# A change to a kernel

A Trainium2 kernel in raw Bass. Each change is traced through the code before it is run; then its result is given, and at the end why.

## The inputs

From the reference program:

~~~python
kernel_name = 'mk_adj_ffn_d1_adj_r2_b4e8ac'
~~~

The reference program's inputs, by name, type and shape:

~~~text
x: float32 [128, 64, 128]
adj: float32 [128, 64, 64]
L0_gnn_W_rel: float32 [128, 128]
L0_gnn_b_rel: float32 [128]
L0_gnn_W_root: float32 [128, 128]
L0_gnn_ln_gamma: float32 [128]
L0_gnn_ln_beta: float32 [128]
L0_ffn_Wg: float32 [8, 128]
L0_ffn_bg: float32 [8]
L0_ffn_W1: float32 [8, 512, 128]
L0_ffn_b1: float32 [8, 512]
L0_ffn_W2: float32 [8, 128, 512]
L0_ffn_b2: float32 [8, 128]
~~~

## The kernel

This version passes the check below. Parts that the changes do not touch are left out, as marked.

~~~python
import concourse.bass as bass
import concourse.mybir as mybir
from contextlib import ExitStack
F32 = mybir.dt.float32
F16 = mybir.dt.float16
I32 = mybir.dt.int32
ACT = mybir.ActivationFunctionType
ALU = mybir.AluOpType
AXX = mybir.AxisListType.X
P = 128
E = 8
HID = 512
C = HID // P
TILES = 64
GT = 4
GW = GT * P
NQ = TILES // GT
GS = (8, 16, 16, 16, 8)
G = len(GS)
LONE = E - 1
T0 = [sum(GS[:g]) for g in range(G + 1)]
Q0 = [t // GT for t in T0]
NB = [s + (LONE + 1) // 2 for s in GS]
P0 = [sum(NB[:g]) for g in range(G + 1)]
NP = P0[G]
TM = max(GS)
NU = [2 * s + LONE for s in GS]
NX = [s + LONE for s in GS]
X0 = [sum(NX[:g]) for g in range(G + 1)]
NXM = max(NX)
BW = 2 * P
CW = 2 * BW
CH = [(g, p, min(2, P0[g + 1] - p)) for g in range(G) for p in range(P0[g], P0[g + 1], 2)]
C0 = [[c[0] for c in CH].index(g) for g in range(G)] + [len(CH)]
CB = [next(i for i, c in enumerate(CH) if c[1] <= p < c[1] + c[2]) for p in range(NP)]
XR, YR = 4, 3
EPS = 1e-5
XS = 4.0
W1S = 32.0
W2S = 64.0
HS = XS * W1S
YS = HS * W2S
NEG = -3.0e38
K_ID, K_ONE, K_M, K_E, K_BREL, K_BG, K_DESC, K_GAM, K_BET, K_PLACE = 0, 128, 256, 384, 512, 640, 648, 656, 657, 658
SIZES = sorted(set(GS))
K_AT = {m: K_PLACE + sum(2 * (k + LONE) for k in SIZES if k < m) for m in SIZES}
K_END = K_PLACE + sum(2 * (k + LONE) for k in SIZES)
H_ID, H_NEG, H_NEG2, H_TRI, H_ONE, H_B2M, H_END = 0, 128, 256, 384, 512, 640, 768
START = {6: 4, 7: 6, 8: 8, 9: 10, 10: 14, 11: 17, 12: 20, 13: 23, 14: 34, 15: 38}
STATS = {2: 0, 3: 9, 4: 30}
ROUTE = {2: 15, 3: 29, 4: 44}
COMBINE = {0: 31, 1: 33, 2: 54, 3: 56, 4: 59, 5: 61, 6: 75, 7: 77, 8: 79, 9: 81}
def turns(n, j, ring):
    return len(range(j, n, ring))
def group_of(n, starts):
    return max(g for g in range(G) if starts[g] <= n)
def build(nc, x, adj, wgn, w1, w2, b1, b2, kf, kh, out):
    ctx = ExitStack()
    with ctx:
        def sb(name, shape, dt=F32):
            return ctx.enter_context(nc.sbuf_tensor(name, shape, dt))
        def pb(name, dt=F32):
            return ctx.enter_context(nc.psum_tensor(name, [P, 512], dt))
        def sem(name):
            return ctx.enter_context(nc.semaphore(name))
        rows = [nc.dram_tensor(f"rows{b}", [max(NU) * P, P], F32, kind="Internal").ap() for b in range(2)]
        yrows = [nc.dram_tensor(f"yrows{g}", [NU[g] * P, P], F32, kind="Internal").ap() for g in range(G)]
        KF = sb("KF", [P, K_END])
        KH = sb("KH", [P, H_END], F16)
        WGN = sb("WGN", [P, 2 * P + E])
        WF = sb("WF", [P, 2 * P + E])
        AF = sb("AF", [P, P])
        X = sb("X", [P, TILES * P])
        ADJ = sb("ADJ", [P, 4 * GW])
        YG = [sb("YG0", [P, 2 * TM * P]), sb("YG1", [P, 2 * TM * P])]
# ... lines 76 to 78 left out
        W2L = sb("W2L", [P, E * HID], F16)
        B2 = sb("B2", [P, E * P], F16)
        N4 = sb("N4", [P, 4 * GW])
        T4 = sb("T4", [P, 4 * GW])
        U4 = sb("U4", [P, 4 * GW])
        SCI, SHI = sb("SCI", [P, 2 * TILES]), sb("SHI", [P, 2 * TILES])
        SC1 = sb("SC1", [P, TILES])
        SCO, SHO = sb("SCO", [P, TILES]), sb("SHO", [P, TILES])
        STI, STO = sb("STI", [P, TM * 6]), sb("STO", [P, 2 * GT * 6])
        MEANI, MDIFI, VARI = sb("MEANI", [P, TM]), sb("MDIFI", [P, TM]), sb("VARI", [P, TM])
        MEANO, MDIFO, VARO = sb("MEANO", [P, 2 * GT]), sb("MDIFO", [P, 2 * GT]), sb("VARO", [P, 2 * GT])
        RAI, RTI = sb("RAI", [P, 2 * TM]), sb("RTI", [P, 2 * TM])
        RAO, RTO = sb("RAO", [P, 2 * GT]), sb("RTO", [P, 2 * GT])
        XHL = sb("XHL", [P, 2 * TM * 2 * P], F16)
        LG = sb("LG", [P, TILES * E])
        LG2 = sb("LG2", [P, TM * E])
        M1, M2, KM = sb("M1", [P, TM]), sb("M2", [P, TM]), sb("KM", [P, TM])
        EQ = sb("EQ", [P, TM * E])
        OH = sb("OH", [P, 2 * TM * E])
        DM, EX, DEN = sb("DM", [P, TM]), sb("EX", [P, TM]), sb("DEN", [P, TM])
        PR = sb("PR", [P, 2 * TILES])
        MK = sb("MK", [P, E * TM], F16)
        TOT, SC, POS = sb("TOT", [P, E * TM]), sb("SC", [P, E * TM]), sb("POS", [P, E * TM])
        CNT = sb("CNT", [P, E])
        CNI = sb("CNI", [P, E], I32)
        UPI, UPF, LNF = sb("UPI", [P, 2 * E], I32), sb("UPF", [P, 2 * E]), sb("LNF", [P, E])
        PEND, LEND = sb("PEND", [P, E]), sb("LEND", [P, E])
        PAT, SHF, FAR = sb("PAT", [P, E]), sb("SHF", [P, E]), sb("FAR", [P, E])
        SLF = sb("SLF", [P, 2 * TM])
        IDX = sb("IDX", [P, 2 * TILES], I32)
        BEF = sb("BEF", [1, NXM * E])
        BEP, BEL = sb("BEP", [1, NXM]), sb("BEL", [1, NXM])
        BEI = sb("BEI", [1, X0[G]], I32)
        IDLE = sb("IDLE", [P, 1])
        B1F, B1H, B1L = sb("B1F", [P, E * HID // P]), sb("B1H", [P, E * HID // P], F16), sb("B1L", [P, E * HID // P], F16)
        XT = sb("XT", [P, XR * 2 * CW], F16)
        YB = sb("YB", [P, YR * CW])
        HH = sb("HH", [P, 2 * C * BW], F16)
        HL = sb("HL", [P, 2 * C * BW], F16)
        B2F, BT = HL[:, :].bitcast(F32), HH[:, 0:E * P]
        ZW = max(NU) * P // 3
        ZERO = XT[:, 0:2 * ZW].bitcast(F32)
        PH = [pb(f"PH{k}") for k in range(4)]
        PY = pb("PY")
        PA, PB, PC = pb("PA"), pb("PB"), pb("PC")
        WB = 2 * [PA, PB, PH[0], PH[1]]
        def banks(n):
            if n >= Q0[2]:
                return PA, PB, PC
            a, b = ((PA, PB), PH[0:2], (PY, PH[3]), (PH[2], PC), (PA, PB), PH[0:2])[n]
            return a, b, b
        kf_in, wgn_in, kh_in = sem("kf_in"), sem("wgn_in"), sem("kh_in")
        x_in = [sem(f"x_in{g}") for g in range(G)]
        adj_zero, adj_in = sem("adj_zero"), [sem(f"adj_in{k}") for k in range(4)]
        w1_in, w2_in, b1_in, b2_in = sem("w1_in"), sem("w2_in"), sem("b1_in"), sem("b2_in")
        zero_made, zero_out = sem("zero_made"), [sem("zero_out0"), sem("zero_out1")]
        fold_made, fold_done, wf_made = sem("fold_made"), sem("fold_done"), sem("wf_made")
        w_done, whi_made, w_rest, wlo_made = sem("w_done"), sem("whi_made"), sem("w_rest"), sem("wlo_made")
        w2hi_made, w2lo_made = sem("w2hi_made"), sem("w2lo_made")
        b1hi_made, b1lo_made, b1_row = sem("b1hi_made"), sem("b1lo_made"), sem("b1_row")
        b2_zero, bt_made, b2_made = sem("b2_zero"), sem("bt_made"), sem("b2_made")
        dve_step, ones_made = sem("dve_step"), sem("ones_made")
        stats_made, sum_made = sem("stats_made"), sem("sum_made")
        h0_dve, h0_act, xn_dve, xn_act = sem("h0_dve"), sem("h0_act"), sem("xn_dve"), sem("xn_act")
        h0T_done, hT_made = sem("h0T_done"), sem("hT_made")
        u_done, u_made, conv_done, conv_read = sem("u_done"), sem("u_made"), sem("conv_done"), sem("conv_read")
        scale_made, xhi_made, xlo_made = sem("scale_made"), sem("xhi_made"), sem("xlo_made")
        xnT_done, xnT_made, score_done, score_made = sem("xnT_done"), sem("xnT_made"), sem("score_done"), sem("score_made")
        gap_made, ex_made, mask_made, rank_done = sem("gap_made"), sem("ex_made"), sem("mask_made"), sem("rank_done")
        rank_used, slots_made, experts_made = sem("rank_used"), sem("slots_made"), sem("experts_made")
        scattered = [sem(f"scattered{g}") for g in range(G)]
        xb_in = [sem(f"xb_in{j}") for j in range(XR)]
# ... lines 151 to 157 left out
        def quad(t, n):
            return t[:, n % 4 * GW:(n % 4 + 1) * GW]
        def tile(t, k):
            return t[:, k * P:(k + 1) * P]
        def by_dve(n):
            return n < Q0[2] and n % 2 == 0
        def wait_normalized(engine, n, dve_sem, act_sem):
            if by_dve(n):
                engine.wait_ge(dve_sem, n // 2 + 1)
            else:
                engine.wait_ge(act_sem, n + 1 - len([k for k in range(n) if by_dve(k)]))
        def hi_lo(n):
            g = group_of(n, Q0)
            t = g % 2 * TM + (n - Q0[g]) * GT
            v = XHL[:, t * 2 * P:(t + GT) * 2 * P].rearrange("p (t s d) -> p s t d", s=2, d=P)
            return v[:, 0], v[:, 1]
        def width(p):
            return P if p + 1 in P0 else BW
        def chunk_rows(ch):
            g, p, n = CH[ch]
            w = sum(width(q) for q in range(p, p + n))
            return g, slice((p - P0[g]) * BW, (p - P0[g]) * BW + w), w
        def layer(bank, p):
            return bank.rearrange("p (c r) -> p c r", r=BW)[:, :, 0:width(p)]
        @block.sync
        def _(sp):
            def load_adj(n):
                d = quad(ADJ, n).rearrange("p (t c) -> p t c", c=P)
                s = adj[:, n * GT * 64:(n + 1) * GT * 64].rearrange("p (t c) -> p t c", c=64)
                sp.dma_start(d[0:64, :, 0:64], s[0:64]).then_inc(adj_in[n % 4], 16)
                sp.dma_start(d[64:P, :, 64:P], s[64:P]).then_inc(adj_in[n % 4], 16)
            def load_x(g):
                a, b = T0[g] * P, T0[g + 1] * P
                sp.dma_start(X[:, a:b], x[:, a:b]).then_inc(x_in[g], 16)
            def load_rows(ch):
                g, r, w = chunk_rows(ch)
                if ch == C0[g]:
                    sp.wait_ge(scattered[g], 2 * GS[g] * 16)
                if ch >= XR:
                    sp.wait_ge(hb_done, CH[ch - XR][1] + CH[ch - XR][2])
                o = XT[:, ch % XR * 2 * CW:ch % XR * 2 * CW + 2 * w].rearrange("p (s r) -> p s r", s=2)
                sp.dma_start_transpose(o, rows[g % 2][r, :].bitcast(F16)).then_inc(xb_in[ch % XR], 16)
            def store_out(n):
                sp.wait_ge(combined, n + 1)
                sp.dma_start(out[:, n * GW:(n + 1) * GW], X[:, n * GW:(n + 1) * GW]).then_inc(out_done, 16)
            def zero_rows(b):
                sp.wait_ge(zero_made, 1)
                sp.dma_start(rows[b].rearrange("(p n b) d -> p n (b d)", p=P, n=3),
                             ZERO.unsqueeze(1).to_broadcast([P, 3, ZW])).then_inc(zero_out[b], 16)
            load_x(0)
            sp.dma_start(KF[:, :], kf[:, :]).then_inc(kf_in, 16)
            sp.dma_start(WGN[:, :], wgn[:, :]).then_inc(wgn_in, 16)
            sp.wait_ge(adj_zero, 1)
            load_adj(0)
            load_adj(1)
            load_x(1)
            sp.dma_start(KH[:, :], kh[:, :]).then_inc(kh_in, 16)
            sp.dma_start(YG[0][:, :], w1[:, :]).then_inc(w1_in, 16)
            sp.dma_start(B1F[:, :], b1[:, :]).then_inc(b1_in, 16)
            load_adj(2)
            load_adj(3)
            sp.dma_start(YG[1][:, :], w2[:, :]).then_inc(w2_in, 16)
            for r in (0, 32):
                sp.dma_start(B2F[r:r + 1, :], b2[:, :]).then_inc(b2_in, 16)
            zero_rows(0)
            for n in (4, 5):
                sp.wait_ge(conv_done, n - 3)
                load_adj(n)
            zero_rows(1)
            sp.wait_ge(b1hi_made, 1)
            sp.dma_start(W1H[P - 1:P, :], B1H[:, :]).then_inc(b1_row, 16)
            sp.wait_ge(b1lo_made, 1)
            sp.dma_start(W1L[P - 1:P, :], B1L[:, :]).then_inc(b1_row, 16)
            for g in range(2, G):
                load_x(g)
            for b in range(2):
                sp.wait_ge(zero_out[b], 16)
            for ch in range(len(CH)):
                load_rows(ch)
                for n, at in START.items():
                    if ch == CB[at] + 2:
                        sp.wait_ge(conv_done, n - 3)
                        load_adj(n)
                for n, at in COMBINE.items():
                    if ch == CB[at] + 6:
                        store_out(n)
            for n in range(NQ):
# ... lines 245 to 248 left out
        def _(pool):
            nc.gpsimd.memset(ADJ[:, :], 0.0).then_inc(adj_zero, 1)
            nc.gpsimd.memset(ZERO, 0.0).then_inc(zero_made, 1)
            nc.gpsimd.memset(B2[:, :], 0.0).then_inc(b2_zero, 1)
            def scatter(g):
                pool.wait_ge(slots_made, g + 1)
                pool.wait_ge(xlo_made, Q0[g + 1])
                pool.wait_ge(xhi_made, Q0[g + 1])
                pool.wait_ge(zero_out[g % 2], 16)
# ... lines 258 to 292 left out
        def _(dve):
            steps = [0]
            def step(ins):
                ins.then_inc(dve_step, 1)
                steps[0] += 1
            def settle():
                dve.wait_ge(dve_step, steps[0])
            def once(ins):
                step(ins)
                settle()
            def guess(a, r, t):
                once(nc.vector.tensor_scalar(t.bitcast(I32), a.bitcast(I32), 1, None, ALU.logical_shift_right))
                once(nc.vector.tensor_scalar(r.bitcast(I32), t.bitcast(I32), -1.0, float(0x5F3759DF), ALU.mult, ALU.add))
            def newton(a, r, t):
                once(nc.vector.tensor_tensor(t, r, r, ALU.mult))
                once(nc.vector.scalar_tensor_tensor(t, t, -0.5, a, ALU.mult, ALU.mult))
                once(nc.vector.scalar_tensor_tensor(r, t, 1.5, r, ALU.add, ALU.mult))
            def moments(st, mean2, mdif, var):
                half = st.rearrange("p (k s) -> p s k", s=6)
                nc.vector.tensor_tensor(mean2, half[:, 1], half[:, 4], ALU.add)
                nc.vector.tensor_tensor(var, half[:, 2], half[:, 5], ALU.add)
                once(nc.vector.tensor_tensor(mdif, half[:, 1], half[:, 4], ALU.subtract))
                once(nc.vector.tensor_tensor(mdif, mdif, mdif, ALU.mult))
                once(nc.vector.scalar_tensor_tensor(var, mdif, P / 4.0, var, ALU.mult, ALU.add))
            def stats_in(g, i):
                if i == 0:
                    dve.wait_ge(x_in[g], 16)
                for k in range(GT * i, GT * i + GT):
                    step(nc.vector.bn_stats(STI[:, 6 * k:6 * k + 6], tile(X, T0[g] + k)))
            def scales_in_first(g):
                n = GS[g]
                settle()
                moments(STI[:, 0:6 * n], MEANI[:, 0:n], MDIFI[:, 0:n], VARI[:, 0:n])
                nc.vector.tensor_scalar(RAI[:, 0:n], VARI[:, 0:n], 1.0 / P, EPS, ALU.mult, ALU.add)
                once(nc.vector.tensor_scalar(RAI[:, n:2 * n], VARI[:, 0:n], (1.0 + EPS) / P, EPS * EPS, ALU.mult, ALU.add))
                a, r, t = RAI[:, 0:2 * n], SCI[:, 2 * T0[g]:2 * T0[g] + 2 * n], RTI[:, 0:2 * n]
                guess(a, r, t)
                newton(a, r, t)
            def scales_in_last(g):
                n, at = GS[g], 2 * T0[g]
                a, r, t = RAI[:, 0:2 * n], SCI[:, at:at + 2 * n], RTI[:, 0:2 * n]
                newton(a, r, t)
                newton(a, r, t)
                nc.vector.tensor_scalar(SC1[:, T0[g]:T0[g] + n], SCI[:, at:at + n], 1.0, None, ALU.add)
                for k in range(2):
                    ins = nc.vector.scalar_tensor_tensor(SHI[:, at + k * n:at + (k + 1) * n], MEANI[:, 0:n], -0.5,
                                                         SCI[:, at + k * n:at + (k + 1) * n], ALU.mult, ALU.mult)
                ins.then_inc(stats_made, 1)
                dve.wait_ge(stats_made, g + 1)
            def norm_in(n):
                g = group_of(n, Q0)
                if n >= 4:
                    dve.wait_ge(xnT_done, n - 3)
                    dve.wait_ge(xhi_made, n - 3)
                for k in range(GT):
                    t = n * GT + k
                    at = 2 * T0[g] + GS[g] + t - T0[g]
                    ins = nc.vector.tensor_scalar(quad(N4, n)[:, k * P:k * P + P - 1], X[:, t * P:t * P + P - 1],
                                                  SCI[:, at:at + 1], SHI[:, at:at + 1], ALU.mult, ALU.add)
                ins.then_inc(h0_dve, 1)
            def residual(n):
                dve.wait_ge(conv_done, n + 1)
                dve.wait_ge(sum_made, n + 1)
                xv = X[:, n * GW:(n + 1) * GW]
                nc.vector.scalar_tensor_tensor(xv, banks(n)[0][:, :], 0.0, xv, ALU.max, ALU.add).then_inc(conv_read, 1)
                dve.wait_ge(conv_read, n + 1)
            def stats_out(n, i):
                for k in range(GT):
                    at = 6 * (GT * i + k)
                    step(nc.vector.bn_stats(STO[:, at:at + 6], tile(X, n * GT + k)))
            def scales_out_first(n, m):
                k = GT * m
                settle()
                moments(STO[:, 0:6 * k], MEANO[:, 0:k], MDIFO[:, 0:k], VARO[:, 0:k])
                once(nc.vector.tensor_scalar(RAO[:, 0:k], VARO[:, 0:k], 1.0 / P, EPS, ALU.mult, ALU.add))
                a, r, t = RAO[:, 0:k], SCO[:, n * GT:n * GT + k], RTO[:, 0:k]
                guess(a, r, t)
                newton(a, r, t)
            def scales_out_last(n, m):
                k = GT * m
                a, r, t = RAO[:, 0:k], SCO[:, n * GT:n * GT + k], RTO[:, 0:k]
                newton(a, r, t)
                newton(a, r, t)
                nc.vector.scalar_tensor_tensor(SHO[:, n * GT:n * GT + k], MEANO[:, 0:k], -0.5, r,
                                               ALU.mult, ALU.mult).then_inc(scale_made, m)
            def norm_out(n):
                dve.wait_ge(scale_made, n + 1)
                for k in range(GT):
                    t = n * GT + k
                    ins = nc.vector.tensor_scalar(quad(N4, n)[:, k * P:k * P + P - 1], X[:, t * P:t * P + P - 1],
                                                  SCO[:, t:t + 1], SHO[:, t:t + 1], ALU.mult, ALU.add)
                ins.then_inc(xn_dve, 1)
            def split_low(n):
                dve.wait_ge(xhi_made, n + 1)
                hi, lo = hi_lo(n)
                nc.vector.scalar_tensor_tensor(lo, quad(N4, n).rearrange("p (t d) -> p t d", d=P), XS, hi,
                                               ALU.mult, ALU.subtract).then_inc(xlo_made, 1)
            def scores(n):
                dve.wait_ge(score_done, n + 1)
                src = banks(n)[0] if n < Q0[2] else PC
                nc.vector.tensor_copy(LG[:, n * GT * E:(n + 1) * GT * E], src[:, 0:GT * E]).then_inc(score_made, 1)
            def te(ap):
                return ap.rearrange("p (t e) -> p t e", e=E)
            def one_hot(m, src, top, oh):
                desc = KF[:, K_DESC:K_DESC + E].unsqueeze(1).to_broadcast([P, m, E])
                eq, km = te(EQ[:, 0:m * E]), KM[:, 0:m]
                once(nc.vector.tensor_reduce(top, te(src), AXX, ALU.max))
                once(nc.vector.tensor_tensor(eq, te(src), top.unsqueeze(2).to_broadcast([P, m, E]), ALU.is_equal))
                once(nc.vector.tensor_tensor(eq, eq, desc, ALU.mult))
                once(nc.vector.tensor_reduce(km, eq, AXX, ALU.max))
                once(nc.vector.tensor_tensor(te(oh), eq, km.unsqueeze(2).to_broadcast([P, m, E]), ALU.is_equal))
            def hots(m):
                return OH[:, 0:m * E], OH[:, TM * E:TM * E + m * E]
            def route_first(g):
                m = GS[g]
                dve.wait_ge(score_made, Q0[g + 1])
                one_hot(m, LG[:, T0[g] * E:T0[g + 1] * E], M1[:, 0:m], hots(m)[0])
            def route_second(g):
                m = GS[g]
                o1, o2 = hots(m)
                once(nc.vector.scalar_tensor_tensor(LG2[:, 0:m * E], o1, NEG, LG[:, T0[g] * E:T0[g + 1] * E], ALU.mult, ALU.add))
                one_hot(m, LG2[:, 0:m * E], M2[:, 0:m], o2)
                nc.vector.tensor_tensor(MK[:, 0:m * E].rearrange("p (e t) -> p t e", t=m), te(o1), te(o2),
                                        ALU.add).then_inc(mask_made, 1)
                nc.vector.tensor_tensor(DM[:, 0:m], M2[:, 0:m], M1[:, 0:m], ALU.subtract).then_inc(gap_made, 1)
            def route_slots(g):
                m = GS[g]
                tot, sc, pos = TOT[:, 0:m * E], SC[:, 0:m * E], POS[:, 0:m * E]
                def et(ap):
                    return ap.rearrange("p (e t) -> p e t", t=m)
                dve.wait_ge(rank_done, g + 1)
                once(nc.vector.tensor_copy(tot, PC[:, E * m:2 * E * m]))
                step(nc.vector.tensor_tensor_scan(sc, KF[:, K_ONE:K_ONE + E * m], tot, 0.0, ALU.mult, ALU.add))
                once(nc.vector.tensor_reduce(CNT[:, :], et(tot), AXX, ALU.add))
                step(nc.vector.tensor_tensor(pos, sc, tot, ALU.subtract))
                once(nc.vector.tensor_scalar(CNI[:, :], CNT[:, :], float(P - 1), None, ALU.add))
                step(nc.vector.tensor_scalar(UPI[:, 0:E], CNI[:, :], 7, None, ALU.logical_shift_right))
                once(nc.vector.tensor_scalar(UPI[:, E:2 * E], CNI[:, :], 8, None, ALU.logical_shift_right))
                step(nc.vector.tensor_tensor(pos, pos, PC[:, 0:E * m], ALU.add))
                once(nc.vector.tensor_copy(UPF[:, :], UPI[:, :]))
                pairs = UPF[:, E:2 * E]
                step(nc.vector.tensor_tensor_scan(PEND[:, :], KF[:, K_ONE:K_ONE + E], pairs, 0.0, ALU.mult, ALU.add))
                once(nc.vector.scalar_tensor_tensor(LNF[:, :], pairs, -2.0, UPF[:, 0:E], ALU.mult, ALU.add))
                step(nc.vector.tensor_tensor_scan(LEND[:, :], KF[:, K_ONE:K_ONE + E], LNF[:, :], 0.0, ALU.mult, ALU.add))
                step(nc.vector.tensor_tensor(SHF[:, :], CNT[:, :], et(sc)[:, :, m - 1], ALU.subtract))
                once(nc.vector.tensor_tensor(PAT[:, :], PEND[:, :], pairs, ALU.subtract))
                step(nc.vector.tensor_scalar(PAT[:, :], PAT[:, :], float(BW), None, ALU.mult))
                step(nc.vector.tensor_tensor(FAR[:, :], LEND[:, :], LNF[:, :], ALU.subtract))
                once(nc.vector.scalar_tensor_tensor(SHF[:, :], LNF[:, :], float(-P), SHF[:, :], ALU.mult, ALU.add))
                step(nc.vector.tensor_scalar(FAR[:, :], FAR[:, :], float(-P), float(P * NU[g]), ALU.mult, ALU.add))
                once(nc.vector.tensor_tensor(SHF[:, :], SHF[:, :], PAT[:, :], ALU.add))
                step(nc.vector.tensor_tensor(FAR[:, :], FAR[:, :], PAT[:, :], ALU.subtract))
                def each(ap):
                    return ap.unsqueeze(2).to_broadcast([P, E, m])
                far = et(EQ[:, 0:m * E])
                once(nc.vector.tensor_tensor(et(pos), et(pos), each(SHF[:, :]), ALU.add))
                once(nc.vector.tensor_tensor(far, et(pos), each(PAT[:, :]), ALU.is_lt))
                once(nc.vector.tensor_tensor(far, far, each(FAR[:, :]), ALU.mult))
                nc.vector.tensor_tensor(et(pos), et(pos), far, ALU.add).then_inc(rank_used, 1)
                dve.wait_ge(rank_used, g + 1)
            def route_rows(g):
                m = GS[g]
                pos = POS[:, 0:m * E].rearrange("p (e t) -> p t e", t=m)
                eq = te(EQ[:, 0:m * E])
                for k in range(2):
                    once(nc.vector.tensor_tensor(eq, te(hots(m)[k]), pos, ALU.mult))
                    once(nc.vector.tensor_reduce(SLF[:, k * m:(k + 1) * m], eq, AXX, ALU.add))
                nc.vector.tensor_copy(IDX[:, 2 * T0[g]:2 * T0[g + 1]], SLF[:, 0:2 * m]).then_inc(slots_made, 1)
            def route_blocks(g):
                m, b = GS[g], NX[g]
                bef = BEF[:, 0:b * E].rearrange("p (b e) -> p b e", e=E)
                bep, bel = BEP[:, 0:b], BEL[:, 0:b]
                def ends(at, sums):
                    once(nc.vector.tensor_tensor(bef, KF[0:1, at:at + b].unsqueeze(2).to_broadcast([1, b, E]),
                                                 sums[0:1, :].unsqueeze(1).to_broadcast([1, b, E]), ALU.is_ge))
                ends(K_AT[m] + b, LEND)
                once(nc.vector.tensor_reduce(bel, bef[:, :, 0:E - 1], AXX, ALU.add))
                ends(K_AT[m], PEND)
                once(nc.vector.tensor_reduce(bep, bef[:, :, 0:E - 1], AXX, ALU.add))
                once(nc.vector.tensor_tensor(bel, bel, bep, ALU.subtract))
                once(nc.vector.tensor_tensor(bel, bel, bef[:, :, E - 1], ALU.mult))
                once(nc.vector.tensor_tensor(bep, bep, bel, ALU.add))
                nc.vector.tensor_scalar(BEI[:, X0[g]:X0[g + 1]], bep, float(P), None, ALU.mult).then_inc(experts_made, 1)
                p1 = PR[:, 2 * T0[g]:2 * T0[g] + m]
                dve.wait_ge(ex_made, g + 1)
                once(nc.vector.tensor_scalar(DEN[:, 0:m], EX[:, 0:m], 1.0, None, ALU.add))
                once(nc.vector.reciprocal(p1, DEN[:, 0:m]))
                once(nc.vector.tensor_tensor(PR[:, 2 * T0[g] + m:2 * T0[g] + 2 * m], EX[:, 0:m], p1, ALU.mult))
            def low_half(p, h):
                dve.wait_ge((hia_made, hib_made)[h], p + 1)
                at = (p % 2 * 2 + h) * 2 * BW
                nc.vector.scalar_tensor_tensor(layer(HL[:, at:at + 2 * BW], p), layer(PH[p % 2 * 2 + h][:, :], p), 0.0,
                                               layer(HH[:, at:at + 2 * BW], p),
                                               ALU.max, ALU.subtract).then_inc((loa_made, lob_made)[h], 1)
            def second_low(a, b):
                for e in range(a, b):
                    dve.wait_ge(w2hi_made, e + 1)
                    at = slice(e * HID, (e + 1) * HID)
                    nc.vector.scalar_tensor_tensor(W2L[:, at], YG[1][:, at], W2S, W2H[:, at], ALU.mult, ALU.subtract).then_inc(w2lo_made, 1)
            def combine(n):
                g = group_of(n, Q0)
                dve.wait_ge(gathered[n], 2 * GT * 16)
                for e in range(2):
                    for k in range(GT):
# ... lines 497 to 505 left out
            nc.vector.memset(N4[:, :].rearrange("p (t d) -> p t d", d=P)[:, :, P - 1:P], 1.0).then_inc(ones_made, 1)
            dve.wait_ge(kf_in, 16)
            once(nc.vector.tensor_scalar(AF[:, :], KF[:, K_M:K_M + P], KF[:, K_GAM:K_GAM + 1], None, ALU.mult))
            nc.vector.tensor_copy(AF[:, P - 1:P], KF[:, K_BET:K_BET + 1]).then_inc(fold_made, 1)
            dve.wait_ge(ones_made, 1)
            for i in range(2):
                stats_in(0, i)
            scales_in_first(0)
            scales_in_last(0)
            norm_in(0)
            for i in range(4):
                stats_in(1, i)
            scales_in_first(1)
            scales_in_last(1)
            norm_in(2)
            def pair_of_quads(n):
                for i in range(2):
                    residual(n + i)
                    stats_out(n + i, i)
                scales_out_first(n, 2)
                scales_out_last(n, 2)
                norm_out(n)
            pair_of_quads(0)
            split_low(0)
            split_low(1)
            scores(0)
            scores(1)
            route_first(0)
            route_second(0)
            norm_in(4)
            route_slots(0)
            route_rows(0)
            route_blocks(0)
            dve.wait_ge(b1hi_made, 1)
            nc.vector.scalar_tensor_tensor(B1L[:, :], B1F[:, :], W1S, B1H[:, :], ALU.mult, ALU.subtract).then_inc(b1lo_made, 1)
            dve.wait_ge(bt_made, 1)
            nc.vector.scalar_tensor_tensor(B2[32:33, :], B2F[32:33, :], YS / 64.0, BT[32:33, :],
                                           ALU.mult, ALU.subtract).then_inc(b2_made, 1)
            pair_of_quads(2)
            second_low(0, 1)
            split_low(2)
            split_low(3)
            second_low(1, 2)
            scores(2)
            second_low(2, 3)
            scores(3)
            pair_of_quads(4)
            second_low(3, 6)
            split_low(4)
            split_low(5)
            second_low(6, 7)
            scores(4)
            second_low(7, 8)
            scores(5)
            route_first(1)
            route_second(1)
            for p in range(NP):
                for n, at in START.items():
                    if p == at + 2:
                        residual(n)
                    if p == at + 3:
                        scales_out_first(n, 1)
                    if p == at + 4:
                        scales_out_last(n, 1)
                low_half(p, 0)
                low_half(p, 1)
                for n, at in START.items():
                    if p == at + 2:
                        stats_out(n, 0)
                    if p == at + 5:
                        split_low(n)
                        scores(n)
                for g, at in STATS.items():
                    for i in range(GS[g] // GT):
# ... lines 580 to 589 left out
                for g, at in ROUTE.items():
                    if p == at:
                        route_first(g)
                    if p == at + 1:
                        route_second(g)
                    if p == at + 2:
                        route_slots(g)
# ... lines 597 to 606 left out
        def _(act):
            def h0_make(n):
                g = group_of(n, Q0)
                act.wait_ge(stats_made, g + 1)
                act.wait_ge(ones_made, 1)
                if n >= 4:
                    act.wait_ge(xnT_done, n - 3)
                    act.wait_ge(xlo_made, n - 3)
                for k in range(GT):
                    t = n * GT + k
                    at = 2 * T0[g] + GS[g] + t - T0[g]
                    ins = nc.scalar.activation(quad(N4, n)[:, k * P:k * P + P - 1], X[:, t * P:t * P + P - 1], ACT.Identity,
                                               bias=SHI[:, at:at + 1], scale=SCI[:, at:at + 1])
                ins.then_inc(h0_act, 1)
            def plus_norm(n):
                g = group_of(n, Q0)
                act.wait_ge(stats_made, g + 1)
                wait_normalized(act, n, h0_dve, h0_act)
                for k in range(GT):
                    t = n * GT + k
                    at = 2 * T0[g] + t - T0[g]
                    ins = nc.scalar.activation(tile(X, t), tile(X, t), ACT.Identity, bias=SHI[:, at:at + 1], scale=SC1[:, t:t + 1])
                ins.then_inc(sum_made, 1)
            def norm_out(n):
                act.wait_ge(scale_made, n + 1)
                for k in range(GT):
                    t = n * GT + k
                    ins = nc.scalar.activation(quad(N4, n)[:, k * P:k * P + P - 1], X[:, t * P:t * P + P - 1], ACT.Identity,
                                               bias=SHO[:, t:t + 1], scale=SCO[:, t:t + 1])
                ins.then_inc(xn_act, 1)
            def hT_copy(n):
                act.wait_ge(h0T_done, n + 1)
                if n >= 4:
                    act.wait_ge(score_done, n - 3)
                nc.scalar.copy(quad(T4, n), banks(n)[0][:, :]).then_inc(hT_made, 1)
            def u_copy(n):
                act.wait_ge(u_done, n + 1)
                nc.scalar.copy(quad(U4, n), banks(n)[1][:, :]).then_inc(u_made, 1)
            def split_high(n):
                wait_normalized(act, n, xn_dve, xn_act)
                g = group_of(n, Q0)
                if g >= 2:
                    act.wait_ge(scattered[g - 2], 2 * GS[g - 2] * 16)
                nc.scalar.activation(hi_lo(n)[0], quad(N4, n).rearrange("p (t d) -> p t d", d=P), ACT.Copy,
                                     scale=XS).then_inc(xhi_made, 1)
            def xnT_copy(n):
                act.wait_ge(xnT_done, n + 1)
                nc.scalar.copy(quad(T4, n), banks(n)[2][:, :]).then_inc(xnT_made, 1)
            def exp_gap(g):
                act.wait_ge(gap_made, g + 1)
                nc.scalar.activation(EX[:, 0:GS[g]], DM[:, 0:GS[g]], ACT.Exp).then_inc(ex_made, 1)
            def weight_high(c):
                act.wait_ge(w_done, c + 1)
                nc.scalar.mul(W1H[0:P - 1, c * HID:(c + 1) * HID], WB[c][0:P - 1, :], W1S).then_inc(whi_made, 1)
            def weight_low(c):
                act.wait_ge(w_rest, c + 1)
                nc.scalar.mul(W1L[0:P - 1, c * HID:(c + 1) * HID], WB[c][0:P - 1, :], W1S).then_inc(wlo_made, 1)
            def second_high(a, b):
                act.wait_ge(w2_in, 16)
                for e in range(a, b):
                    nc.scalar.mul(W2H[:, e * HID:(e + 1) * HID], YG[1][:, e * HID:(e + 1) * HID], W2S).then_inc(w2hi_made, 1)
            def four_high(a):
                for c in range(a, a + 4):
                    weight_high(c)
            def four_low(a):
                for c in range(a, a + 4):
                    weight_low(c)
            def high_half(p, h):
                act.wait_ge((ha_done, hb_done)[h], p + 1)
                if p >= 2:
                    act.wait_ge(y_done, p - 1)
                at = (p % 2 * 2 + h) * 2 * BW
                nc.scalar.activation(layer(HH[:, at:at + 2 * BW], p), layer(PH[p % 2 * 2 + h][:, :], p), ACT.Relu).then_inc((hia_made, hib_made)[h], 1)
            def y_copy(p):
                ch = CB[p]
                act.wait_ge(y_done, p + 1)
                if p == CH[ch][1] and ch >= YR:
                    act.wait_ge(y_out[ch % YR], 16 * (ch // YR))
                at = ch % YR * CW + (p - CH[ch][1]) * BW
                nc.scalar.mul(YB[:, at:at + width(p)], PY[:, 0:width(p)], 1.0 / YS).then_inc(y_made, 1)
            def store_y(ch):
                g, r, w = chunk_rows(ch)
                act.wait_ge(y_made, CH[ch][1] + CH[ch][2])
                act.dma_start(yrows[g][r, :].rearrange("(k p) d -> p k d", p=P),
                              YB[:, ch % YR * CW:ch % YR * CW + w].rearrange("p (k d) -> p k d", d=P)).then_inc(y_out[ch % YR], 16)
            act.wait_ge(b2_zero, 1)
            nc.scalar.activation(IDLE[:, :], B2[:, 0:1], ACT.Identity)
            act.wait_ge(fold_done, 1)
            nc.scalar.copy(WF[:, :], PA[:, 0:2 * P + E]).then_inc(wf_made, 1)
            h0_make(1)
            for n in (0, 1):
                hT_copy(n)
            for n in (0, 1):
                u_copy(n)
            plus_norm(0)
            h0_make(3)
            plus_norm(1)
            for n in (2, 3):
                hT_copy(n)
            for n in (2, 3):
                u_copy(n)
            plus_norm(2)
            norm_out(1)
            for n in (0, 1):
                split_high(n)
            for n in (0, 1):
                xnT_copy(n)
            plus_norm(3)
            h0_make(5)
            four_high(0)
            exp_gap(0)
            four_low(0)
            four_high(4)
            four_low(4)
            act.wait_ge(b1_in, 16)
            nc.scalar.mul(B1H[:, :], B1F[:, :], W1S).then_inc(b1hi_made, 1)
            act.wait_ge(b2_in, 32)
            nc.scalar.activation(B2[0:1, :], B2F[0:1, :], ACT.Copy, scale=YS / 64.0).then_inc(b2_made, 1)
            nc.scalar.activation(BT[32:33, :], B2F[32:33, :], ACT.Copy, scale=YS / 64.0).then_inc(bt_made, 1)
            for n in (4, 5):
                hT_copy(n)
            for n in (4, 5):
                u_copy(n)
            second_high(0, 4)
            norm_out(3)
            for n in (2, 3):
                split_high(n)
            for n in (2, 3):
                xnT_copy(n)
            for n in (4, 5):
                plus_norm(n)
            second_high(4, 8)
            norm_out(5)
            for n in (4, 5):
                split_high(n)
            for n in (4, 5):
                xnT_copy(n)
            act.wait_ge(b2_made, 2)
            for p in range(NP):
                if p == 2:
                    exp_gap(1)
                high_half(p, 0)
                high_half(p, 1)
                for ch, (g, first, n) in enumerate(CH):
                    if p == first + n + 1:
                        store_y(ch)
                for n, at in START.items():
                    if p == at + 5:
                        xnT_copy(n)
                    if p == at + 1:
                        u_copy(n)
                if p:
                    y_copy(p - 1)
                for n, at in START.items():
                    if p == at - 1:
                        h0_make(n)
                for n, at in START.items():
                    if p == at + 5:
                        split_high(n)
                    if p == at + 4:
                        norm_out(n)
                    if p == at + 1:
                        plus_norm(n)
                    if p == at:
                        hT_copy(n)
                for g, at in ROUTE.items():
                    if p == at + 2:
                        exp_gap(g)
            y_copy(NP - 1)
            for ch, (g, first, n) in enumerate(CH):
# ... lines 777 to 779 left out
        def _(pe):
            ident, ident16 = KF[:, K_ID:K_ID + P], KH[:, H_ID:H_ID + P]
            def h0_transpose(n):
                wait_normalized(pe, n, h0_dve, h0_act)
                for k in range(GT):
                    last = nc.tensor.transpose(tile(banks(n)[0], k), tile(quad(N4, n), k), ident)
                last.then_inc(h0T_done, 1)
            def relation(n):
                pe.wait_ge(hT_made, n + 1)
                for k in range(GT):
                    last = nc.tensor.matmul(tile(banks(n)[1], k), tile(quad(T4, n), k), WF[:, 0:P], start=True, stop=True)
                last.then_inc(u_done, 1)
            def convolve(n):
                pe.wait_ge(u_made, n + 1)
                pe.wait_ge(adj_in[n % 4], 32 * (n // 4 + 1))
                for k in range(GT):
                    o = tile(banks(n)[0], k)
                    nc.tensor.matmul(o, tile(quad(T4, n), k), WF[:, P:2 * P], start=True, stop=False)
                    last = nc.tensor.matmul(o, tile(quad(ADJ, n), k), tile(quad(U4, n), k), start=False, stop=True)
                last.then_inc(conv_done, 1)
            def xn_transpose(n):
                wait_normalized(pe, n, xn_dve, xn_act)
                for k in range(GT):
                    last = nc.tensor.transpose(tile(banks(n)[2], k), tile(quad(N4, n), k), ident)
                last.then_inc(xnT_done, 1)
            def score(n):
                pe.wait_ge(xnT_made, n + 1)
                bank = banks(n)[0] if n < Q0[2] else PC
                if n < Q0[2]:
                    pe.wait_ge(conv_read, n + 1)
                for k in range(GT):
                    last = nc.tensor.matmul(bank[:, k * E:(k + 1) * E], tile(quad(T4, n), k), WF[:, 2 * P:2 * P + E], start=True, stop=True)
                last.then_inc(score_done, 1)
            def rank(g):
                m = GS[g] * E
                pe.wait_ge(mask_made, g + 1)
                nc.tensor.matmul(PC[:, 0:m], KH[:, H_TRI:H_TRI + P], MK[:, 0:m], start=True, stop=True)
                nc.tensor.matmul(PC[:, m:2 * m], KH[:, H_ONE:H_ONE + P], MK[:, 0:m], start=True, stop=True).then_inc(rank_done, 1)
            def weight_whole(c):
                if c >= 4:
                    pe.wait_ge(wlo_made, c - 3)
                nc.tensor.matmul(WB[c][0:P - 1, :], KF[:, K_M:K_M + P - 1], YG[0][:, c * HID:(c + 1) * HID],
                                 start=True, stop=True).then_inc(w_done, 1)
            def weight_rest(c):
                pe.wait_ge(whi_made, c + 1)
                nc.tensor.matmul(WB[c][0:P - 1, :], KH[0:P - 1, H_NEG:H_NEG + P - 1], W1H[0:P - 1, c * HID:(c + 1) * HID],
                                 start=False, stop=True, skip_group_check=True).then_inc(w_rest, 1)
            def four_whole(a):
                for c in range(a, a + 4):
                    weight_whole(c)
            def four_rest(a):
                for c in range(a, a + 4):
                    weight_rest(c)
            def experts(p):
                g = group_of(p, P0)
                k = p - P0[g]
                own = X0[g] + k if k < GS[g] else X0[g] + GS[g] + 2 * (k - GS[g])
                return [nc.values_load(BEI[0:1, i:i + 1], engines=(mybir.EngineType.PE,), min_val=0, max_val=(E - 1) * P,
                                       skip_runtime_bounds_check_because="the count of ends at or under a place is at most seven")
                        for i in range(own, own + (2 if k >= GS[g] and width(p) == BW else 1))]
            def hidden(p, es):
# ... lines 841 to 846 left out
                for h in range(2):
                    if p >= 2:
                        pe.wait_ge((loa_made, lob_made)[h], p - 1)
                    for k, e in enumerate(es):
                        hi, lo = XT[:, at + k * w:at + (k + 1) * w], XT[:, lo_at + k * w:lo_at + (k + 1) * w]
                        for c in (2 * h, 2 * h + 1):
                            o = PH[p % 2 * 2 + h][:, c % 2 * BW + k * w:c % 2 * BW + (k + 1) * w]
                            wh = W1H[:, bass.ds(e * C + c * P, P)]
                            wl = W1L[:, bass.ds(e * C + c * P, P)]
# ... lines 856 to 859 left out
            def output(p, es):
# ... lines 861 to 865 left out
                for k, e in enumerate(es):
                    ts = range(k * n, (k + 1) * n)
                    b2 = B2[:, bass.ds(e, P)]
                    if n == 2:
                        b2 = b2.unsqueeze(1).to_broadcast([P, 2, P])
                    nc.tensor.matmul(PY[:, k * n * P:(k + 1) * n * P], KH[:, H_B2M:H_B2M + P], b2,
                                     start=True, stop=False, skip_group_check=True)
                    for c in range(C):
                        wh = W2H[:, bass.ds(e * C + c * P, P)]
                        wl = W2L[:, bass.ds(e * C + c * P, P)]
                        for t in ts:
                            at = (p % 2 * C + c) * BW + t * P
                            o = PY[:, t * P:(t + 1) * P]
                            nc.tensor.matmul(o, HH[:, at:at + P], wh, start=False, stop=False, skip_group_check=True)
                            nc.tensor.matmul(o, HL[:, at:at + P], wh, start=False, stop=False, skip_group_check=True)
                        for t in ts:
                            at = (p % 2 * C + c) * BW + t * P
                            o = PY[:, t * P:(t + 1) * P]
                            last = nc.tensor.matmul(o, HH[:, at:at + P], wl, start=False, stop=c == C - 1, skip_group_check=True)
                last.then_inc(y_done, 1)
            pe.wait_ge(kf_in, 16)
            pe.wait_ge(wgn_in, 16)
            pe.wait_ge(fold_made, 1)
            nc.tensor.matmul(PA[:, 0:P], AF[:, :], WGN[:, 0:P], start=True, stop=True)
            nc.tensor.matmul(PA[:, P:2 * P], AF[:, :], WGN[:, P:2 * P], start=True, stop=False)
            nc.tensor.matmul(PA[:, P:2 * P], KF[0:1, K_E:K_E + P], KF[0:1, K_BREL:K_BREL + P], start=False, stop=True)
            nc.tensor.matmul(PA[:, 2 * P:2 * P + E], KF[:, K_M:K_M + P], WGN[:, 2 * P:2 * P + E], start=True, stop=False)
            nc.tensor.matmul(PA[:, 2 * P:2 * P + E], KF[0:1, K_E:K_E + P], KF[0:1, K_BG:K_BG + E], start=False, stop=True).then_inc(fold_done, 1)
            pe.wait_ge(wf_made, 1)
            def first_half(a, b):
                for n in (a, b):
                    h0_transpose(n)
                for n in (a, b):
                    relation(n)
                for n in (a, b):
                    convolve(n)
            first_half(0, 1)
            first_half(2, 3)
            for n in (0, 1):
                xn_transpose(n)
            for n in (0, 1):
                score(n)
            pe.wait_ge(kh_in, 16)
            pe.wait_ge(w1_in, 16)
            pe.wait_ge(score_made, 2)
            four_whole(0)
            rank(0)
            four_rest(0)
            four_whole(4)
            four_rest(4)
            pe.wait_ge(wlo_made, 8)
            first_half(4, 5)
            for n in (2, 3):
                if n == 3:
                    pe.wait_ge(rank_used, 1)
                xn_transpose(n)
            for n in (2, 3):
                score(n)
            for n in (4, 5):
                xn_transpose(n)
            for n in (4, 5):
                score(n)
            pe.wait_ge(b1_row, 32)
            pe.wait_ge(b2_made, 2)
            pe.wait_ge(score_made, Q0[2])
            before = None
            for p in range(NP):
                if p in P0:
                    pe.wait_ge(experts_made, P0.index(p) + 1)
                es = experts(p)
                hidden(p, es)
                if p == 1:
                    rank(1)
                    pe.wait_ge(w2lo_made, E)
                for g, at in ROUTE.items():
                    if p == at + 2:
                        pe.wait_ge(score_made, Q0[g + 1])
                        rank(g)
                for n, at in START.items():
                    if p == at + 5:
                        pe.wait_ge(score_made, n)
                        pe.wait_ge(rank_used, group_of(n, Q0))
                        xn_transpose(n)
                    if p == at + 1:
                        pe.wait_ge(u_made, n)
                        relation(n)
                if p:
                    output(p - 1, before)
                before = es
                for n, at in START.items():
                    if p == at + 5:
                        score(n)
                    if p == at + 1:
                        convolve(n)
                    if p == at:
                        pe.wait_ge(conv_read, n)
                        pe.wait_ge(score_made, min(n, Q0[2]))
                        h0_transpose(n)
            output(NP - 1, before)
def kernel(**inputs):
# ... lines 966 to 968 left out
    def c(a):
        return np.ascontiguousarray(a)
# ... lines 971 to 1003 left out
    aps = {n: nc.dram_tensor("in_" + n, v.shape, mybir.dt.from_np(v.dtype), kind="ExternalInput").ap()
           for n, v in arrays.items()}
    out = nc.dram_tensor("out", (P, TILES * P), F32, kind="ExternalOutput").ap()
# ... lines 1007 to 1011 left out
~~~

## The check

Each version is built for the chip and then run in the instruction-level simulator with its race detector on. The run must end, and the outputs must be finite and agree with the reference within bounds. A version can fail by a data race, a semaphore race, a deadlock, NaN or inf, wrong values, a read of memory that it has not written, or a refusal by the build. The simulator fills memory that was never written with NaN and refuses most reads of bytes that still belong to an earlier tile. The race detector takes semaphore waits and drains, with what follows from them, as order. Queue order serves between TensorE's matmuls and transposes, except in the row-tile case below; on another engine it does not order a compute instruction's write after an earlier compute instruction's read, whatever the distance. It also counts as data races, when nothing orders them, two engines on one PSUM bank and 32-partition quadrant, reads included; two matmuls from different row tiles of one tiling mode into one bank and quadrant; and two Pool instructions in which different Q7 cores both read or both write the same 16 partitions, the cores being counted from each operand's start partition. A wait on an engine's compute instruction covers its earlier compute instructions. Most reads of SBUF or PSUM bytes last written under another tensor's name are refused, padding included.

## Change 1, to the kernel above

~~~diff
--- before.py
+++ after.py
@@ -121,7 +121,7 @@
         PH = [pb(f"PH{k}") for k in range(4)]
         PY = pb("PY")
         PA, PB, PC = pb("PA"), pb("PB"), pb("PC")
-        WB = 2 * [PA, PB, PH[0], PH[1]]
+        WB = [PB, PH[1], PH[3], PC, PB, PH[1], PY, PH[2]]
         def banks(n):
             if n >= Q0[2]:
                 return PA, PB, PC
@@ -219,10 +219,10 @@
             sp.dma_start(YG[1][:, :], w2[:, :]).then_inc(w2_in, 16)
             for r in (0, 32):
                 sp.dma_start(B2F[r:r + 1, :], b2[:, :]).then_inc(b2_in, 16)
-            zero_rows(0)
             for n in (4, 5):
                 sp.wait_ge(conv_done, n - 3)
                 load_adj(n)
+            zero_rows(0)
             zero_rows(1)
             sp.wait_ge(b1hi_made, 1)
             sp.dma_start(W1H[P - 1:P, :], B1H[:, :]).then_inc(b1_row, 16)
@@ -344,6 +344,7 @@
                 if n >= 4:
                     dve.wait_ge(xnT_done, n - 3)
                     dve.wait_ge(xhi_made, n - 3)
+                    dve.wait_ge(xlo_made, n - 3)
                 for k in range(GT):
                     t = n * GT + k
                     at = 2 * T0[g] + GS[g] + t - T0[g]
@@ -528,37 +529,44 @@
             pair_of_quads(0)
             split_low(0)
             split_low(1)
+            norm_in(4)
             scores(0)
             scores(1)
             route_first(0)
             route_second(0)
-            norm_in(4)
+            residual(2)
+            stats_out(2, 0)
             route_slots(0)
             route_rows(0)
+            residual(3)
+            stats_out(3, 1)
+            scales_out_first(2, 2)
+            scales_out_last(2, 2)
+            norm_out(2)
             route_blocks(0)
             dve.wait_ge(b1hi_made, 1)
             nc.vector.scalar_tensor_tensor(B1L[:, :], B1F[:, :], W1S, B1H[:, :], ALU.mult, ALU.subtract).then_inc(b1lo_made, 1)
+            for i in range(2):
+                residual(4 + i)
+                stats_out(4 + i, i)
+            split_low(2)
+            split_low(3)
+            scales_out_first(4, 2)
+            scales_out_last(4, 2)
+            norm_out(4)
+            second_low(0, 2)
+            scores(2)
+            scores(3)
+            split_low(4)
+            split_low(5)
+            scores(4)
+            scores(5)
+            route_first(1)
+            route_second(1)
             dve.wait_ge(bt_made, 1)
             nc.vector.scalar_tensor_tensor(B2[32:33, :], B2F[32:33, :], YS / 64.0, BT[32:33, :],
                                            ALU.mult, ALU.subtract).then_inc(b2_made, 1)
-            pair_of_quads(2)
-            second_low(0, 1)
-            split_low(2)
-            split_low(3)
-            second_low(1, 2)
-            scores(2)
-            second_low(2, 3)
-            scores(3)
-            pair_of_quads(4)
-            second_low(3, 6)
-            split_low(4)
-            split_low(5)
-            second_low(6, 7)
-            scores(4)
-            second_low(7, 8)
-            scores(5)
-            route_first(1)
-            route_second(1)
+            second_low(2, 8)
             for p in range(NP):
                 for n, at in START.items():
                     if p == at + 2:
@@ -711,36 +719,36 @@
                 split_high(n)
             for n in (0, 1):
                 xnT_copy(n)
+            h0_make(5)
             plus_norm(3)
-            h0_make(5)
-            four_high(0)
-            exp_gap(0)
-            four_low(0)
-            four_high(4)
-            four_low(4)
-            act.wait_ge(b1_in, 16)
-            nc.scalar.mul(B1H[:, :], B1F[:, :], W1S).then_inc(b1hi_made, 1)
-            act.wait_ge(b2_in, 32)
-            nc.scalar.activation(B2[0:1, :], B2F[0:1, :], ACT.Copy, scale=YS / 64.0).then_inc(b2_made, 1)
-            nc.scalar.activation(BT[32:33, :], B2F[32:33, :], ACT.Copy, scale=YS / 64.0).then_inc(bt_made, 1)
             for n in (4, 5):
                 hT_copy(n)
             for n in (4, 5):
                 u_copy(n)
-            second_high(0, 4)
+            exp_gap(0)
+            plus_norm(4)
+            act.wait_ge(b1_in, 16)
+            nc.scalar.mul(B1H[:, :], B1F[:, :], W1S).then_inc(b1hi_made, 1)
+            four_high(0)
+            plus_norm(5)
+            four_low(0)
             norm_out(3)
             for n in (2, 3):
                 split_high(n)
+            four_high(4)
+            four_low(4)
+            second_high(0, 2)
             for n in (2, 3):
                 xnT_copy(n)
-            for n in (4, 5):
-                plus_norm(n)
-            second_high(4, 8)
             norm_out(5)
             for n in (4, 5):
                 split_high(n)
             for n in (4, 5):
                 xnT_copy(n)
+            act.wait_ge(b2_in, 32)
+            nc.scalar.activation(B2[0:1, :], B2F[0:1, :], ACT.Copy, scale=YS / 64.0).then_inc(b2_made, 1)
+            nc.scalar.activation(BT[32:33, :], B2F[32:33, :], ACT.Copy, scale=YS / 64.0).then_inc(bt_made, 1)
+            second_high(2, 8)
             act.wait_ge(b2_made, 2)
             for p in range(NP):
                 if p == 2:
@@ -816,8 +824,12 @@
                 nc.tensor.matmul(PC[:, 0:m], KH[:, H_TRI:H_TRI + P], MK[:, 0:m], start=True, stop=True)
                 nc.tensor.matmul(PC[:, m:2 * m], KH[:, H_ONE:H_ONE + P], MK[:, 0:m], start=True, stop=True).then_inc(rank_done, 1)
             def weight_whole(c):
-                if c >= 4:
+                if c == 3:
+                    pe.wait_ge(rank_used, 1)
+                if c in (4, 5):
                     pe.wait_ge(wlo_made, c - 3)
+                if c >= 6:
+                    pe.wait_ge(conv_read, c - 3)
                 nc.tensor.matmul(WB[c][0:P - 1, :], KF[:, K_M:K_M + P - 1], YG[0][:, c * HID:(c + 1) * HID],
                                  start=True, stop=True).then_inc(w_done, 1)
             def weight_rest(c):
@@ -905,19 +917,22 @@
                 xn_transpose(n)
             for n in (0, 1):
                 score(n)
+            pe.wait_ge(score_made, 2)
+            for n in (4, 5):
+                h0_transpose(n)
+            for n in (4, 5):
+                relation(n)
             pe.wait_ge(kh_in, 16)
+            rank(0)
+            for n in (4, 5):
+                convolve(n)
             pe.wait_ge(w1_in, 16)
-            pe.wait_ge(score_made, 2)
             four_whole(0)
-            rank(0)
             four_rest(0)
             four_whole(4)
             four_rest(4)
             pe.wait_ge(wlo_made, 8)
-            first_half(4, 5)
             for n in (2, 3):
-                if n == 3:
-                    pe.wait_ge(rank_used, 1)
                 xn_transpose(n)
             for n in (2, 3):
                 score(n)
~~~

### Trace

1. The hunks in order:
 - `WB` becomes `[PB, PH[1], PH[3], PC, PB, PH[1], PY, PH[2]]`.
 - SP: `zero_rows(0)` moves after `load_adj(4)` and `load_adj(5)`.
 - `norm_in` gains a wait on `xlo_made`, n-3.
 - DVE: `norm_in(4)` goes before the scores. Quads 2 and 3 interleave with routing of group 0. Route group 1 and the B2 row move, and `second_low` becomes (0,2) then (2,8).
 - ACT: `h0_make(5)` goes before `plus_norm(3)`. Quads 4 and 5 come before the W1 work, and B1H, B2/BT and `second_high` are regrouped.
 - PE: `weight_whole` waits become `rank_used`, `wlo_made` or `conv_read`.
 - PE main: quads 4 and 5 and `rank(0)` come ahead of the weights, and the `rank_used` wait before `xn_transpose(3)` goes.

2. Banks before the weights. `banks(4)` is PA, PB and `banks(5)` is PH[0], PH[1]. `h0_transpose(4)` overwrites PA, which DVE copies in `scores(0)`; `pe.wait_ge(score_made, 2)` stands before it and covers PH[0] too. `relation(4)` overwrites PB, read by `xnT_copy(0)`; `score(0)` and `score(1)` waited for `xnT_made` 1 and 2. `convolve(4)` rewrites PA after `u_made` 5, and on ACT `u_copy(4)` follows `hT_copy(4)` and `hT_copy(5)`, so those reads are covered.

3. Does `rank(0)` hit PC too early? PC last held u of quad 3. `convolve(3)` waited for `u_made` 4, so the ACT read is over. `kh_in` now precedes `rank(0)`, and `mask_made` 1 covers MK.

4. Weight banks, c by c.
 - c=0 in PB and c=1 in PH[1]: u of quads 4 and 5 was read, as `convolve(4)` and `convolve(5)` waited for `u_made` 5 and 6.
 - c=2 in PH[3]: u of quad 2, `u_made` 3.
 - c=3 in PC: `pe.wait_ge(rank_used, 1)`, signalled by the last DVE instruction of `route_slots(0)`, after both reads of PC.
 - c=4 and 5 reuse PB and PH[1] after `wlo_made` 1 and 2, the ACT reads of c=0 and 1.
 - c=6 in PY waits for `conv_read` 3 (`residual(2)`), c=7 in PH[2] for `conv_read` 4 (`residual(3)`).
 Every previous reader is named.

5. Do the accumulations survive? `weight_rest` adds with start=False. Between `four_whole(0)` and `four_rest(0)` nothing else writes PB, PH[1], PH[3] or PC, and c=4 to 7 are likewise distinct. The Trainium skill says a first matmul clears bits over its bank and quadrants only, so the four partial sums stand. Adding waits for `whi_made`, so ACT is not reading then.

6. After the weights, `wlo_made` 8 frees all of these banks from ACT. `xn_transpose(2)` and `xn_transpose(3)` go to PH[3] and PC, scores 2 and 3 to PY and PH[2], transposes 4 and 5 to PB and PH[1], scores 4 and 5 to PA and PH[0] with `conv_read` 5 and 6. The deleted `rank_used` wait lives on in c=3, earlier on PE.

7. N4 quad 0 in `norm_in(4)`: could it overwrite what `split_low(0)`, just ahead on DVE, still reads? In the old order many settles lay between. The added wait is `xlo_made` 1, signalled by that very read. PE's read has `xnT_done` 1, ACT's has `xhi_made` 1. `h0_make(5)` on quad 1 waits for `xnT_done` 2 and `xlo_made` 2; the latter implies `split_high(1)` ended. The counts `h0_dve` 3 and `h0_act` 3 match norm_in 0, 2, 4 and h0_make 1, 3, 5.

8. T4 and U4 quads 0 and 1. `hT_copy(4)` waits for `score_done` 1, so the xnT data was consumed. `u_copy(4)` waits for `u_done` 5, which on PE follows `convolve(0)`; a wait covers earlier PE instructions. ADJ quad 0: `load_adj(4)` waits for `conv_done` 1, and `convolve(4)` for `adj_in[0]` 64.

9. Small DVE statistics. `stats_out(2, 0)` writes STO[0:24], read by `moments` of pair 0; the `once` calls there closed it. `stats_out(3, 1)` writes STO[24:48], and `scales_out_first(2, 2)` settles before reading. `residual(4)` then refills STO after those settles. MEANO is rewritten in `scales_out_first(4, 2)`; its last reader is the SHO instruction, whose `scale_made` (2 to 4) `norm_out(2)` waited past 3. Routing uses EQ, OH, SC and POS, disjoint from these.

10. In-place X. `residual(2..5)` wait for `sum_made` 3 to 6; ACT keeps `plus_norm` in order 0 to 5. `plus_norm(4)` waits for `h0_dve` 3 and `plus_norm(5)` for `h0_act` 3, so normalising reads the old X. `norm_out(2)` and `norm_out(4)` write N4 after `conv_read`, hence after the h0 transposes.

11. Is there a cycle?
 - DVE reaches `route_slots(0)` needing `rank_done` 1; PE needs `hT_made` 5 and 6, from ACT after `plus_norm(3)`, which needs only old signals and `norm_in(4)`, already issued.
 - `route_blocks(0)` needs `ex_made` 1: ACT gets there after `u_copy(5)`, fed by relations that precede `rank(0)`.
 - `residual(5)` needs `plus_norm(5)`, behind `four_high(0)`, behind c=3 and `rank_used`, already given.
 - `norm_out(3)` on ACT needs `scale_made` 4, issued by DVE before `b1hi_made` is waited for; B1H itself precedes `four_high(0)`.
 - `split_low(2)` needs `xhi_made` 3, after `four_low(0)`; PE serves `four_rest(0)` without DVE.
 - `four_rest(4)` needs `four_high(4)`, after `split_high(3)`, whose inputs exist. `second_low(0, 2)` needs `second_high(0, 2)`, after `four_low(4)`.
 - `norm_out(5)` needs `scale_made` 6, given before `second_low(0, 2)`.
 - DVE's B2 row needs `bt_made`, after `xnT_copy(5)`; PE supplies that with `xn_dve` 3. `second_low(2, 8)` follows `second_high(2, 8)`, and neither waits on the PE loop.
 No cycle closes.

12. Moved B2/BT lines. B2F and BT alias HL and HH; first loop writes of those come after ACT's `b2_made` 2 and PE's. The DVE row's zeroing is covered through `bt_made`, since ACT waited for `b2_zero` first. `w2lo_made` reaches 8 for PE at p=1. `rank(1)` finds `mask_made` 2 already due before the B2 row.

13. `zero_rows` later: the ZERO region in XT is overwritten only by `load_rows`, after both `zero_out` waits; scatter's printed wait on `zero_out[g % 2]` holds. The waits of gather on YG, and the rest of scatter, are left out; w1 and w2 readers keep their semaphores.

14. No fault was found. The riskiest access is the c=3 weight product into PC beside the rank counts, closed by `pe.wait_ge(rank_used, 1)`; next is `norm_in(4)` behind `split_low(0)`, closed by the new `xlo_made` wait. The forecast is a pass, with remaining doubt in the unseen gather waits.

Verdict before the run: it passes the check (chance of passing: 88 in 100).

### Result

The version passed the check. It also gave the right result on a Trainium2 chip.

## Why change 1 passed

A near version failed with a data race:

~~~text
RaceCondition: Single-core race (core 0)
WRITE(N4) without proper synchronization with prior op READ(N4) which is DVE instruction #110, but this WRITE is only synchronized with DVE instructions through #109.
Prior Instruction I-1251 : DVE TensorScalarPtr wait:S[xhi_made]>=1 out=[dt.float16@XHL_set+128:[[8192, 128], [256, 4], [1, 128]]] in=[dt.float32@N4_set:[[2048, 128], [1, 512]], 4, dt.float16@XHL_set:[[8192, 128], [256, 4], [1, 128]]] op0=AluOpType.mult reverse0=False op1=AluOpType.subtract reverse1=False apply_transpose=False is_tensor_scalar_addr=False is_scalar_tensor_tensor=True is_tensor_tensor_scan=False negate_second_output=False  update:S[xlo_made]++1
[cut]
~~~

From that version to this one:

~~~diff
--- before.py
+++ after.py
@@ -345,4 +345,5 @@
                     dve.wait_ge(xnT_done, n - 3)
                     dve.wait_ge(xhi_made, n - 3)
+                    dve.wait_ge(xlo_made, n - 3)
                 for k in range(GT):
                     t = n * GT + k
@@ -544,4 +545,6 @@
             norm_out(2)
             route_blocks(0)
+            dve.wait_ge(b1hi_made, 1)
+            nc.vector.scalar_tensor_tensor(B1L[:, :], B1F[:, :], W1S, B1H[:, :], ALU.mult, ALU.subtract).then_inc(b1lo_made, 1)
             for i in range(2):
                 residual(4 + i)
@@ -561,6 +564,4 @@
             route_first(1)
             route_second(1)
-            dve.wait_ge(b1hi_made, 1)
-            nc.vector.scalar_tensor_tensor(B1L[:, :], B1F[:, :], W1S, B1H[:, :], ALU.mult, ALU.subtract).then_inc(b1lo_made, 1)
             dve.wait_ge(bt_made, 1)
             nc.vector.scalar_tensor_tensor(B2[32:33, :], B2F[32:33, :], YS / 64.0, BT[32:33, :],
~~~

The easiest place to break was `norm_in(4)`, which change 1 puts right behind `split_low(0)` and `split_low(1)` on DVE. It writes quad 0 of `N4` (4 % 4 = 0), and `split_low(0)` reads that same quad as `quad(N4, n)`. Both run on DVE. The stated rule of the check is that queue order there does not order a write after an earlier read.

In the kernel before, many `once` calls in `route_first(0)` and `route_second(0)` stood between them, and each waits on a later DVE increment, which covers the earlier read.

The added `dve.wait_ge(xlo_made, n - 3)` asks for 1, the increment of `split_low(0)` itself, so the read has ended before the write.

The near version lacks that line. Its message names a write to `N4` against DVE instruction #110, I-1251, which waits `xhi_made` >= 1, reads `N4` and updates `xlo_made`: that is `split_low(0)`. The write was synchronized only through #109. The message does not print the writer; it is likely the first `tensor_scalar` of `norm_in(4)`. The other differing lines move the `B1L` computation and touch no `N4`.

The trace in hindsight. The forecast was right. Step 7 decided it: it asked whether `norm_in(4)` overwrites what `split_low(0)` still reads and closed it with the added wait, the point on which the near version failed.

In step 10, "`residual(2..5)` wait for `sum_made` 3 to 6" is correct. In step 9, "`norm_out(2)` waited past 3" is loose only in wording: `dve.wait_ge(scale_made, n + 1)` asks for 3, and `scale_made` then goes from 2 to 4 in one increment, so the claim stands. Step 9 is false in one name: "`residual(4)` then refills STO". `residual` writes `X`; it is `stats_out(4, 0)` that refills `STO`, still after those settles, so the conclusion of the step holds.

Step 13 rested on left-out lines of scatter and gather; the pass settles for the simulator that they cause no fault there. The chip gave the right result too.

To carry over. When a change moves a DVE write close behind a DVE read of the same buffer, look for a wait on that read's own semaphore or a later DVE one, because the waits that used to stand between may have been moved away.
